# A change to a kernel

A Trainium2 kernel in raw Bass. Each change is traced through the code before it is run; then its result is given, and at the end why.

## The inputs

From the reference program:

~~~python
kernel_name = 'mk_gnn_ffn_d2_gnn_r32_cc86c4'
~~~

The reference program's inputs, by name, type and shape:

~~~text
x: float32 [256, 512]
src: int32 [4352]
dst: int32 [4352]
edge_attr_512: float32 [4352, 512]
L0_gnn_W: float32 [512, 512]
L0_gnn_b: float32 [512]
L0_gnn_diffusion_weights: float32 [4]
L0_ffn_Wr: float32 [512, 4]
L0_ffn_br: float32 [4]
L0_ffn_Wgate: float32 [4, 512, 4]
L0_ffn_bgate: float32 [4, 4]
L0_ffn_W1: float32 [16, 512, 64]
L0_ffn_W3: float32 [16, 512, 64]
L0_ffn_W2: float32 [16, 64, 512]
L1_gnn_path_coeffs: float32 [64]
L1_gnn_path_indices: int32 [64, 3]
L1_ffn_controller: float32 [512, 16, 4]
L1_ffn_f1: float32 [512, 16, 4, 32]
L1_ffn_f2: float32 [16, 4, 32, 512]
~~~

## The kernel

This version passes the check below. Parts that the changes do not touch are left out, as marked.

~~~python
import concourse.bass as bass
from concourse import mybir
from contextlib import ExitStack
def graph_and_experts(nc, x, src, dst, edge, gnn_w, gnn_b, diff_w, wr, br, wgate, bgate,
                      w1, w3, w2, coef, paths, ctrl, f1, f2, out):
    F32, BF16, I32 = mybir.dt.float32, mybir.dt.bfloat16, mybir.dt.int32
    ALU, ACT, AX = mybir.AluOpType, mybir.ActivationFunctionType, mybir.AxisListType
    P = 128
    N, D = x.shape
    H = N // P
    KC = D // P
    E = src.shape[0]
    T = E // P
    NP = coef.shape[0]
    U = 32
    NS = D // U
    G = wr.shape[1]
    EX = wgate.shape[1]
    HC = w2.shape[0] // P
    STEPS = diff_w.shape[0] - 1
    TG = 16
    NG = N // TG
    ES = ctrl.shape[1]
    FC = f2.shape[0] // P
    EQ = ES // FC
    FE = P // EQ
    PH = P // TG
    ROWQ = 4
    RQ = P // ROWQ
    EQX = EX // ROWQ
    QF = FC // EQ
    GR = 32 // TG
    NR = P // 32
    BLOCKS = [10, 14, 10]
    FIRST = [0, 10, 24]
    KEPT = [8, 6, 4]
    PT = 4
    PE_TILES = BLOCKS[0]
    PT2 = [k - PT for k in KEPT]
    ROW_PATHS = -(-NP // 3)
    COL_PATHS = -(-NP // 6)
    assert NS ** 6 <= 2 ** 24
    LEAD, REST_LEAD = 6, 11
    NB = len(BLOCKS)
    QT = -(-PE_TILES // 4)
    BMAX = max(BLOCKS)
    LATE = FIRST[2]
    SLOTS = 12
    OWN_SLOTS, XN_SLOTS, PART_SLOTS = 5, 2, 3
    DR = 5
    BEHIND = 14
    DIRECT = [0, 8, 0]
    SPLIT = 8
    KEPT_AT = BLOCKS[2] - KEPT[2] - (BLOCKS[2] - SPLIT)
    OH_A, OH_B = 7, 9
    STEP_W = N + 2
    assert sum(BLOCKS) == T and STEPS == 3
    with ExitStack() as ctx:
        def sb(name, shape, dt=F32):
            return ctx.enter_context(nc.sbuf_tensor(name, shape, dt))
        def sem(name):
            return ctx.enter_context(nc.semaphore(name))
        psum = ctx.enter_context(nc.psum_tensor("psum", [P, 8 * 512], F32))
        bank = [psum[:, i * 512:(i + 1) * 512] for i in range(8)]
        def path_sums(k):
            return psum[:, 4 * 512:].rearrange("p (s e) -> p s e", e=PT * U)[:, bass.ds(k, 1), :].rearrange("p o e -> p (o e)")
        def more_sums(b, k):
            n = PT2[b] * U
            return psum[:, 0:NS * n].rearrange("p (s e) -> p s e", e=n)[:, bass.ds(k, 1), :].rearrange("p o e -> p (o e)")
        xs = sb("xs", [P, H, D])
        xn = sb("xn", [P, H, D])
        edges = sb("edges", [P, T, D])
        src_t = sb("src_t", [P, H, PE_TILES * P], BF16)
        xn_rows = nc.dram_tensor("xn_rows", [N, D], F32, kind="Internal").ap()
# ... lines 75 to 94 left out
        def extra_slots(room, n):
            return room[:, 0:n * BMAX * U].rearrange("p (s t u) -> p s t u", s=n, u=U)
# ... lines 97 to 101 left out
        def slot(n):
            return slots[n % SLOTS]
        def direct(b, p):
            return p < DIRECT[b]
        def carve(base, dt_size=4):
# ... lines 107 to 124 left out
        take = carve(big[:, :])
        w_sb = take([KC, D])
        w1_sb = take([KC, w1.shape[1]])
        w3_sb = take([KC, w3.shape[1]])
        w2_sb = take([HC, D])
        src_oh = take([T, N], BF16)
# ... lines 131 to 144 left out
        take = carve(late)
        xnT = take([KC, N])
        bias_b = take([D])
        eye = take([H, N])
        adj = take([H, N])
        cur = take([H, D])
        cmat = take([H, N])
        link_b = take([H, N], BF16)
# ... lines 153 to 156 left out
        series, series2 = (xparts[:, k].rearrange("p h d -> p (h d)").bitcast(F32).rearrange("p (h n) -> p h n", h=H)
                           for k in range(2))
        src_bc = carve(small)([PE_TILES * P], BF16)
        rest = carve(small)([H, D])
        take = carve(late)
        take([KC, N])
        hT = take([HC, N])
        gate = [take([N]), take([N])]
# ... lines 165 to 168 left out
        dw_b = take([STEPS + 1])
        route_bias = take([G + EX])
        tw_sb = take([H * EX])
        w_cat = take([KC, G + EX])
        take = carve(edges[:, 0:LATE, :].rearrange("p t f -> p (t f)"))
        f1_sb = take([KC, f1.shape[1]])
        f2_lo = take([6, D])
        ctrl_sb = take([KC, ES])
        f2_hi = carve(late)([FC - 6, D])
        take = carve(big[:, :])
        set_of, row_sets, row_group = take([EQ]), take([P // EQ]), take([PH])
        group_of, pair_of = take([PH]), take([GR])
        set_wide, group_wide = take([P]), take([P])
        xnT2 = take([KC, N])
        logit = take([P])
        top = take([PH])
        permT = take([P])
        permT_b = take([P], BF16)
        perm_r = take([H, FC, GR, EQ])
        yT = take([KC, FC, NG * EQ])
        back = take([H, QF, P])
        hid_x = take([2, EQ, P])
        hid_bd = take([FC, NG * EQ])
        made_rows = take([QF, H, D])
        def load_words(engine, lo, n):
            regs = [engine.alloc_register(f"{engine.engine.name}_word{load_words.made + i}") for i in range(n)]
            load_words.made += n
            engine.load(regs, path_w[0:1, lo:lo + n])
            return [engine.snap(r, donate=True, min_val=0, max_val=NS ** 6 - 1) for r in regs]
        load_words.made = 0
        def moved(engine, value, top):
            reg = engine.alloc_register(f"{engine.engine.name}_moved{load_words.made}")
            load_words.made += 1
            engine.reg_mov(reg, value)
            return engine.snap(reg, donate=True, min_val=0, max_val=top)
        def move_word(engine, words, i):
            words[i] = moved(engine, words[i], NS ** 6 - 1)
        def column(word, field):
            v = word
            if field:
                v = v // NS ** field
            if field < 5:
                v = v % NS
            return nc.s_assert_within(v, 0, NS - 1,
                                      skip_runtime_bounds_check_because="segment numbers are below the segments")
        def segment(ap, seg):
            return ap.rearrange("p t (s u) -> p t s u", u=U)[:, :, bass.ds(seg, 1), :].rearrange("p t o u -> p t (o u)")
        def first_column(words, p):
            return column(words[p % ROW_PATHS], 2 * (p // ROW_PATHS))
        def out_column(words, p):
            return column(words[p % ROW_PATHS], 2 * (p // ROW_PATHS) + 1)
        def single_column(words, p):
            return column(words[p // 6], p % 6)
        def scatter_order(b):
            tiles = [FIRST[b] + i % BLOCKS[b] for i in range(KEPT[b], KEPT[b] + BLOCKS[b])]
            return [(FIRST[b] + i, t) for i, t in enumerate(tiles)]
        def tile_sums(b, t):
            i = t - FIRST[b]
            return kept_sums[b][:, i, :] if i < KEPT[b] else rest_sums[b][:, i - KEPT[b], :]
        def scatter_paths(b):
            n = BLOCKS[b - 1] if b else 0
            return [1 + i * (NP - 4) // n for i in range(n)]
        scatter_tile = {n: t for b in range(NB) for n, t in scatter_order(b)}
        split_tiles = [t for _, t in scatter_order(NB - 1)][BLOCKS[NB - 1] - SPLIT:]
        def gather_bank(t):
            return bank[(0, 1, 2, 4, 5, 6, 7, 3)[t % 8]]
        def copied_before(t):
            return (t + 1) // 2
        def sum_banks(b):
            return [4, 5, 6, 7] + list(range(PT2[b]))
        def banks_before(b):
            return sum(len(sum_banks(i)) for i in range(b))
        def rows_bank(q, h):
            return bank[(6, 7, 0, 1, 2, 3, 4, 5)[H * q + h]]
        def f2_sb(c):
            return f2_lo[:, c, :] if c < 6 else f2_hi[:, c - 6, :]
# ... lines 245 to 249 left out
        made = sem("made")
        const = sem("const")
        chain = sem("chain")
        var_ready, root_ready = sem("var_ready"), sem("root_ready")
# ... lines 254 to 256 left out
        shift_v, shift_a = sem("shift_v"), sem("shift_a")
        h_ps, h_ready = sem("h_ps"), sem("h_ready")
        bc_ps, bc_copied, src_made = sem("bc_ps"), sem("bc_copied"), sem("src_made")
        cnt_ps, link_ready, sym_ps, adj_ready = (sem(n) for n in ("cnt_ps", "link_ready", "sym_ps", "adj_ready"))
        cmat_ready, s2_ps, s3_ps, series_ready, series2_ready = (
            sem(n) for n in ("cmat_ready", "s2_ps", "s3_ps", "series_ready", "series2_ready"))
# ... lines 263 to 285 left out
        def by_vector(t):
            return t % 3 == 2
        def halves(ap):
            return ap.rearrange("(h p) f -> p h f", p=P)
        def rows(ap):
            return ap.rearrange("(c p) n -> p c n", p=P)
        edge_v = edge.rearrange("(p t) f -> p t f", p=P)
        @block.sync
        def _(sp):
# ... lines 295 to 297 left out
            sp.dma_start(w_sb, rows(gnn_w)).then_inc(w_in, 16)
            sp.dma_start(bias_b, gnn_b.rearrange("(o n) -> o n", o=1).broadcast_to([P, D])).then_inc(bias_in, 16)
            sp.dma_start(dw_b, diff_w.rearrange("(o n) -> o n", o=1).broadcast_to([P, STEPS + 1])).then_inc(bias_in, 16)
            sp.dma_start(route_bias[:, 0:G], br.rearrange("(o n) -> o n", o=1).broadcast_to([P, G])).then_inc(small_in, 16)
# ... lines 302 to 320 left out
            w = f1.shape[1] // 2
            for i in range(2 * KC):
                sp.wait_ge(mults, NP * (NB - 1) + 4 + 5 * i)
                sp.dma_start(f1_sb[:, i // 2, i % 2 * w:(i % 2 + 1) * w], rows(f1)[:, i // 2, i % 2 * w:(i % 2 + 1) * w])\
# ... lines 325 to 335 left out
        def _(pool):
            def eye_of(ap, base, made_at):
                pool.wait_ge(made, made_at)
                return nc.gpsimd.affine_select(out=ap, in_=ap, compare_op=ALU.not_equal, fill=1.0, base=base,
                                               pattern=[[-1, ap.shape[-1]]], channel_multiplier=1)
            nc.gpsimd.memset(ident[:], 0.0).then_inc(made, 1)
            nc.gpsimd.memset(ident_b, 0.0).then_inc(made, 1)
            nc.gpsimd.memset(eye, 0.0).then_inc(made, 1)
            nc.gpsimd.memset(zero_b[:], 0.0).then_inc(const, 1)
            nc.gpsimd.iota(iota_w[:], pattern=[[1, STEP_W]], base=0, channel_multiplier=0,
                           allow_small_or_imprecise_dtypes=True).then_inc(const, 1)
            nc.gpsimd.iota(node_id[:], pattern=[[P, H]], base=0, channel_multiplier=1,
                           allow_small_or_imprecise_dtypes=True).then_inc(const, 1)
            nc.gpsimd.memset(eps[:], 1e-5).then_inc(const, 1)
            eye_of(ident[:], 0, 1).then_inc(const, 1)
            eye_of(ident_b, 0, 2).then_inc(const, 1)
            for h in range(H):
                eye_of(eye[:, h, :], P * h, 3).then_inc(const, 1)
            pool.wait_ge(xn_ready, 2 * H)
            nc.gpsimd.memset(spread, 0.0).then_inc(made, 1)
# ... lines 356 to 360 left out
            def gather_rows(b):
                if b == 1:
                    pool.wait_ge(xn_out, 16 * H)
                else:
                    pool.wait_ge(mults, NP * (b - 1))
                for i in range(BLOCKS[b]):
                    nc.gpsimd.indirect_dma_start(
                        out=x1g[b % 2][:, i, :], out_offset=None, in_=xn_rows,
                        in_offset=bass.IndirectOffsetOnAxis(ap=idx_i[:, 0, FIRST[b] + i:FIRST[b] + i + 1], axis=0))\
                        .then_inc(row_in[b], 16)
# ... lines 371 to 385 left out
        def _(act):
            def root_of_variance(n, h):
                act.wait_ge(var_ready, H * n + h + 1)
                nc.scalar.activation(root[:, h:h + 1], mv[:, h, 1:2], ACT.Sqrt, bias=eps[:]).then_inc(root_ready, 1)
            def copy_xnT(stage, to):
                act.wait_ge(xnT_ps, 2 * stage + 1)
                nc.scalar.activation(to[:, 0:2, :].rearrange("p c n -> p (c n)"), bank[0], ACT.Copy)\
                    .then_inc(xnT_ready, 1)
            act.wait_ge(const, 4)
            def copy_broadcast(lo, hi):
                for q in range(lo, hi):
                    n = min(4, PE_TILES - 4 * q) * P
                    act.wait_ge(bc_ps, q + 1)
                    nc.scalar.activation(src_bc[:, q * 512:q * 512 + n], bank[6 + q % 2][:, 0:n], ACT.Copy)\
                        .then_inc(bc_copied, 1)
            nc.scalar.activation(root[:, H:H + 1], eps[:], ACT.Sqrt)
            scalar_tiles = [t for t in range(T) if not by_vector(t)]
            def make_steps(lo, hi):
                for t in scalar_tiles[lo:hi]:
                    nc.scalar.activation(steps[:, t, :], iota_w[:], ACT.Sign, bias=idx_f[:, 2, t:t + 1], scale=-1.0)\
                        .then_inc(steps_a, 1)
# ... lines 407 to 442 left out
            def copy_gathered(t):
                act.wait_ge(gat_ps, t + 1)
                nc.scalar.activation(x1g[0][:, t, :], gather_bank(t), ACT.Copy).then_inc(gathered, 1)
            def one_hot(n):
                if n >= DR:
                    act.wait_ge(scattered, n - DR + 1)
                nc.scalar.activation(dst_oh[:, n % DR, :], dst_ohb[:, scatter_tile[n], :], ACT.Copy).then_inc(dst_made, 1)
            def scattered_at(n):
                b = max(i for i in range(NB) if FIRST[i] <= n)
                return NP * (b + 1) + scatter_paths(b + 1)[n - FIRST[b]]
# ... lines 453 to 517 left out
            kept_banks = len(sum_banks(NB - 1))
            for i in range(SPLIT + 1):
                if i == KEPT_AT:
                    act.wait_ge(block_out, banks_before(NB))
                if i < SPLIT:
                    nc.scalar.activation(sum_parts[:, i, 0, :], tile_sums(NB - 1, split_tiles[i]), ACT.Copy).then_inc(hi_done, 1)
                if i:
                    act.wait_ge(left_done, i)
                    nc.scalar.activation(sum_parts[:, i - 1, 1, :], tile_sums(NB - 1, split_tiles[i - 1]), ACT.Copy)\
                        .then_inc(mid_done, 1)
                    if i < KEPT_AT:
                        copy_sums(NB - 1, (i - 1) * kept_banks // (KEPT_AT - 1), i * kept_banks // (KEPT_AT - 1))
            def keep_x3(h):
                act.wait_ge(xn_ready, 3 * H + h + 1)
                nc.scalar.activation(xs[:, h, :], bank[2 + h], ACT.Copy).then_inc(x3_ready, 1)
            for h in range(H):
                root_of_variance(3, h)
            keep_x3(0)
            copy_xnT(2, xnT2)
            keep_x3(1)
            for i in range(0, H * NR, 2):
                act.wait_ge(y_ps, i + 1)
                nc.scalar.activation(yT[:, :, :, 8 * i:8 * i + 8].rearrange("p k c n -> p (k c) n"),
                                     bank[i].rearrange("p (a n) -> p a n", n=GR * EQ), ACT.Copy).then_inc(y_even, 1)
            def keep_hidden(k):
                act.wait_ge(hidT_ps, k + 1)
                nc.scalar.activation(hid_bd[:, 8 * k:8 * k + 8, :].rearrange("p c n -> p (c n)"), bank[4 + k], ACT.Copy)\
                    .then_inc(bd_made, 1)
            keep_hidden(0)
            for q in range(QF):
                if q == 1:
                    keep_hidden(1)
                act.wait_ge(rows_ps, H * q + 1)
                nc.scalar.activation(made_rows[:, q, 0, :], rows_bank(q, 0), ACT.Copy).then_inc(rows_h0, 1)
        @block.vector
        def _(dve):
            links = [0]
            lns = [0]
            def link(ins):
                links[0] += 1
                ins.then_inc(chain, 1)
                dve.wait_ge(chain, links[0])
            def variance(h, of=xs[:]):
                link(nc.vector.bn_stats(out=stats[:, h, :], in_=of[:, h, :]))
                nc.vector.bn_aggr(out=mv[:, h, :], in_=stats[:, h, :]).then_inc(var_ready, 1)
            def normalise(h, of=xs[:]):
                lns[0] += 1
                dve.wait_ge(root_ready, lns[0])
                link(nc.vector.reciprocal(rstd[:, h:h + 1], root[:, h:h + 1]))
                nc.vector.tensor_scalar(xn[:, h, :], of[:, h, :], mv[:, h, 0:1], rstd[:, h:h + 1],
                                        ALU.subtract, ALU.mult).then_inc(xn_ready, 1)
            def copy_xnT(stage, to):
                dve.wait_ge(xnT_ps, 2 * stage + 2)
                nc.vector.tensor_copy(to[:, 2:4, :].rearrange("p c n -> p (c n)"), bank[1]).then_inc(xnT_ready, 1)
            def one_hots(lo, hi):
                for t in range(lo, hi):
                    nc.vector.tensor_scalar(src_oh[:, t, :], iota_b, idx_f[:, 0, t:t + 1], None, ALU.is_equal)\
                        .then_inc(onehot, 1)
                    if by_vector(t):
                        nc.vector.tensor_scalar(steps[:, t, :], iota_w[:], idx_f[:, 2, t:t + 1], None, ALU.is_le)\
                            .then_inc(steps_v, 1)
            def dst_one_hots(lo, hi):
                for t in range(lo, hi):
                    nc.vector.tensor_scalar(dst_ohb[:, t, :], iota_b, idx_f[:, 1, t:t + 1], None, ALU.is_equal)\
                        .then_inc(dst_hot, 1)
            dve.wait_ge(idx_in, 32)
            nc.vector.tensor_copy(src_b, idx_i[:, 0]).then_inc(idx_ready, 1)
            nc.vector.tensor_scalar(idx_f[:, 2], idx_i[:, 1], 0.5, None, ALU.add).then_inc(idx_ready, 1)
            nc.vector.tensor_copy(idx_f[:, 0:2], idx_i).then_inc(idx_ready, 1)
            dve.wait_ge(idx_ready, 3)
            dve.wait_ge(const, 3)
            one_hots(0, OH_A)
            dve.wait_ge(x_in, 16)
            for h in range(H):
                variance(h)
            one_hots(OH_A, OH_B)
            for h in range(H):
                normalise(h)
            one_hots(OH_B, T)
            dve.wait_ge(cnt_ps, 1)
            nc.vector.tensor_copy(shifted[:, 1, :], bank[5][:, 1:N + 1]).then_inc(shift_v, 1)
            for h in range(H):
                dve.wait_ge((shift_a, shift_v)[h], 1)
                nc.vector.tensor_tensor(link_b[:, h, :], bank[4 + h][:, 0:N], shifted[:, h, :], ALU.is_gt)\
                    .then_inc(link_ready, 1)
            def src_one_hots(lo, hi):
                for q in range(lo, hi):
                    n = min(4, PE_TILES - 4 * q) * P
                    dve.wait_ge(bc_copied, q + 1)
                    for h in range(H):
                        nc.vector.tensor_scalar(src_t[:, h, q * 512:q * 512 + n], src_bc[:, q * 512:q * 512 + n],
                                                node_id[:, h:h + 1], None, ALU.is_equal).then_inc(src_made, 1)
            dve.wait_ge(bias_in, 32)
            src_one_hots(0, 1)
            dve.wait_ge(sym_ps, 1)
            for h in range(H):
                last = nc.vector.scalar_tensor_tensor(out=adj[:, h, :], in0=bank[0][:, h * N:(h + 1) * N], scalar=0.5,
                                                      in1=eye[:, h, :], op0=ALU.is_gt, op1=ALU.add,
                                                      accum_out=rsum[:, h, :])
                last.then_inc(adj_ready, 1)
            dve.wait_ge(adj_ready, H)
            link(nc.vector.tensor_scalar(rsum, rsum, 1.0, None, ALU.max))
            link(nc.vector.reciprocal(rinv, rsum))
            for h in range(H):
                nc.vector.tensor_scalar(cmat[:, h, :], adj[:, h, :], rinv[:, h, :], None, ALU.mult).then_inc(cmat_ready, 1)
            link(nc.vector.tensor_scalar(series2, adj, dw_b[:, 2:3], None, ALU.mult))
            nc.vector.tensor_scalar(series, adj, dw_b[:, 1:2], None, ALU.mult).then_inc(chain, 1)
            nc.vector.tensor_scalar(w0sum, rsum, dw_b[:, 0:1], None, ALU.mult).then_inc(chain, 1)
            links[0] += 2
            dve.wait_ge(chain, links[0])
            for h in range(H):
                link(nc.vector.scalar_tensor_tensor(out=series[:, h, :], in0=eye[:, h, :], scalar=w0sum[:, h, :],
                                                    in1=series[:, h, :], op0=ALU.mult, op1=ALU.add))
            dve.wait_ge(h_ps, 1)
            nc.vector.tensor_tensor(cur[:, 0, :], bank[2], bias_b, ALU.add).then_inc(h_ready, 1)
            src_one_hots(1, 2)
            dve.wait_ge(s2_ps, 1)
            for h in range(H):
                nc.vector.scalar_tensor_tensor(out=series2[:, h, :], in0=bank[1][:, h * N:(h + 1) * N], scalar=dw_b[:, 3:4],
                                               in1=series2[:, h, :], op0=ALU.mult, op1=ALU.add).then_inc(series2_ready, 1)
            dve.wait_ge(h_ps, 2)
            nc.vector.tensor_tensor(cur[:, 1, :], bank[3], bias_b, ALU.add).then_inc(h_ready, 1)
            src_one_hots(2, 3)
            dve.wait_ge(s3_ps, 1)
            for h in range(H):
                nc.vector.tensor_tensor(series[:, h, :], series[:, h, :], bank[4][:, h * N:(h + 1) * N], ALU.add)\
                    .then_inc(series_ready, 1)
            for h in range(H):
                dve.wait_ge(relu_done, h + 1)
                link(nc.vector.tensor_tensor(xs[:, h, :], xs[:, h, :], xn[:, h, :], ALU.add))
                variance(h)
            for h in range(H):
                normalise(h)
            copy_xnT(1, xnT)
            dve.wait_ge(small_in, 16 * 5)
            R = H * (1 + G)
            sm = [0]
            def room(n):
                v = small[:, sm[0]:sm[0] + n]
                sm[0] += n
                return v
            prob = room(R * G)
            p2 = prob.rearrange("p (r k) -> p r k", k=G)
            dve.wait_ge(logit_ps, 1)
            link(nc.vector.tensor_tensor(prob.rearrange("p (h k) -> p h k", h=H),
                                         bank[6][:, 0:R * G].rearrange("p (h k) -> p h k", h=H),
                                         route_bias.rearrange("p (o k) -> p o k", o=1).broadcast_to([P, H, G + EX]), ALU.add))
            mx = room(R).rearrange("p (r o) -> p r o", o=1)
            link(nc.vector.tensor_reduce(mx, p2, AX.X, ALU.max))
            nc.vector.tensor_tensor(p2, p2, mx.broadcast_to([P, R, G]), ALU.subtract).then_inc(route_in, 1)
            dve.wait_ge(exp_done, 1)
            link(nc.vector.tensor_reduce(mx, p2, AX.X, ALU.add))
            link(nc.vector.reciprocal(mx, mx))
            link(nc.vector.tensor_tensor(p2, p2, mx.broadcast_to([P, R, G]), ALU.mult))
            def pairs():
                return room(R * G * G).rearrange("p (r i j) -> p r i j", i=G, j=G)
            gt, eq = pairs(), pairs()
            low = room(G * G).rearrange("p (i j) -> p i j", j=G)
            for i in range(G):
                for j in range(G):
                    last = nc.vector.memset(low[:, i, j:j + 1], 1.0 if j < i else 0.0)
            link(last)
            pj = p2.rearrange("p r (o k) -> p r o k", o=1).broadcast_to([P, R, G, G])
            pi = p2.rearrange("p r (k o) -> p r k o", o=1).broadcast_to([P, R, G, G])
            link(nc.vector.tensor_tensor(gt, pj, pi, ALU.is_gt))
            link(nc.vector.tensor_tensor(eq, pj, pi, ALU.is_equal))
            link(nc.vector.tensor_tensor(
                eq.rearrange("p r i j -> p r (i j)"), eq.rearrange("p r i j -> p r (i j)"),
                low.rearrange("p (o i) j -> p o (i j)", o=1).broadcast_to([P, R, G * G]), ALU.mult))
            link(nc.vector.tensor_tensor(gt, gt, eq, ALU.add))
            rank = room(R * G).rearrange("p (r k) -> p r k", k=G)
            link(nc.vector.tensor_reduce(rank.rearrange("p r (k o) -> p r k o", o=1), gt, AX.X, ALU.add))
            first, second = (room(R * G).rearrange("p (r k) -> p r k", k=G) for _ in range(2))
            s1, s2, keep = (room(R).rearrange("p (r o) -> p r o", o=1) for _ in range(3))
            link(nc.vector.scalar_tensor_tensor(out=first, in0=rank, scalar=0.0, in1=p2, op0=ALU.is_equal, op1=ALU.mult))
            link(nc.vector.scalar_tensor_tensor(out=second, in0=rank, scalar=1.0, in1=p2, op0=ALU.is_equal, op1=ALU.mult))
            link(nc.vector.tensor_reduce(s1, first, AX.X, ALU.add))
            link(nc.vector.tensor_reduce(s2, second, AX.X, ALU.add))
            link(nc.vector.tensor_tensor(keep, s1, s2, ALU.add))
            link(nc.vector.tensor_scalar(keep, keep, 0.9, None, ALU.is_le))
            link(nc.vector.tensor_tensor(s2, s2, keep, ALU.mult))
            link(nc.vector.tensor_tensor(second, second, keep.broadcast_to([P, R, G]), ALU.mult))
            link(nc.vector.tensor_tensor(first, first, second, ALU.add))
            link(nc.vector.scalar_tensor_tensor(out=s1, in0=s1, scalar=1e-9, in1=s2, op0=ALU.add, op1=ALU.add))
            link(nc.vector.reciprocal(s1, s1))
            link(nc.vector.tensor_tensor(first, first, s1.broadcast_to([P, R, G]), ALU.mult))
            tw = tw_sb.rearrange("p (h g k) -> p h g k", h=H, g=G)
            fh = first.rearrange("p (h r) k -> p h r k", h=H)
            for h in range(H):
                nc.vector.scalar_tensor_tensor(
                    out=tw[:, h], in0=fh[:, h, 0, :].rearrange("p (k o) -> p k o", o=1).broadcast_to([P, G, G]),
                    scalar=float(G) ** -0.5, in1=fh[:, h, 1:, :], op0=ALU.mult, op1=ALU.mult).then_inc(tw_ready, 1)
            def pack_paths():
                def part(lo, n):
                    return path_w[:, lo:lo + n].rearrange("o (n k) -> o n k", k=1)
                dve.wait_ge(path_in, 16)
                for field in range(1, 6):
                    for at, count, every in ((0, ROW_PATHS, 2), (ROW_PATHS, COL_PATHS, 1), (ROW_PATHS + COL_PATHS, COL_PATHS, 1)):
                        if every == 2:
                            of, k0, k = [range(f // 2 * count, min(f // 2 * count + count, NP)) for f in (0, field)], 0, (0, 2)[field % 2]
                        else:
                            of, k0 = [range(f, NP, 6) for f in (0, field)], 1 if at == ROW_PATHS else 2
                            k = k0
                        first, more = of
                        n = len(more)
                        last = nc.vector.scalar_tensor_tensor(
                            out=part(at, n), in0=path_i[:, more.start:more.stop:more.step, k:k + 1], scalar=float(NS ** field),
                            in1=part(at, n) if field > 1 else path_i[:, first.start:first.stop:first.step, k0:k0 + 1],
                            op0=ALU.mult, op1=ALU.add)
                        last.then_inc(packed if field == 5 else chain, 1)
                    if field < 5:
                        links[0] += 3
                        dve.wait_ge(chain, links[0])
            def hidden(c):
                dve.wait_ge(gated, c + 1)
                nc.vector.tensor_tensor(hT[:, c, :], gate[c % 2], bank[2 + c % 4][:, N:2 * N], ALU.mult).then_inc(hid, 1)
            for c in range(HC):
                if c == 2:
                    dve.wait_ge(twT_ps, 1)
                    for j in range(ROWQ):
                        nc.vector.tensor_copy(twT[j * RQ:j * RQ + EX, :], bank[7][0:EX, 0:N]).then_inc(twT_ready, 1)
                hidden(c)
                if c == 0:
# ... lines 741 to 748 left out
            for h in range(H):
                dve.wait_ge(down_ps, h + 1)
                nc.vector.tensor_tensor(xs[:, h, :], xs[:, h, :], bank[2 + h], ALU.add).then_inc(x2_ready, 1)
                dve.wait_ge(x2_ready, h + 1)
                variance(h)
# ... lines 754 to 769 left out
            def multiply(n):
# ... lines 771 to 794 left out
                nc.vector.tensor_tensor(v, segment(xg[:, 0:tiles, :], first_column(words[b], p)), v, ALU.mult).then_inc(mults, 1)
            def add(n):
                b, p = divmod(n, NP)
                if p == 0:
                    dve.wait_ge(mults, n + 1)
                    dve.wait_ge(cleared[b], 1 if b < NB - 1 else BLOCKS[b] - KEPT[b])
                if n:
                    dve.wait_ge(sums, n)
                v = segment(rest_sums[b], out_column(words[b], p))
                nc.vector.tensor_tensor(v, v, slot(n)[:, KEPT[b]:BLOCKS[b], :], ALU.add).then_inc(sums, 1)
            multiply(0)
            for n in range(NP * NB):
                if n + 1 < NP * NB:
                    multiply(n + 1)
                add(n)
            for i in range(SPLIT + 1):
                if i < SPLIT:
                    v = tile_sums(NB - 1, split_tiles[i])
                    dve.wait_ge(hi_done, i + 1)
                    nc.vector.tensor_tensor(v, v, sum_parts[:, i, 0, :], ALU.subtract).then_inc(left_done, 1)
                if i:
                    dve.wait_ge(mid_done, i)
                    nc.vector.tensor_tensor(sum_parts[:, i - 1, 2, :], tile_sums(NB - 1, split_tiles[i - 1]),
                                            sum_parts[:, i - 1, 1, :], ALU.subtract).then_inc(lo_done, 1)
            dve.wait_ge(mults, NP * NB)
            def fold(to, of, k):
                return nc.vector.tensor_reduce(to.rearrange("p (e o) -> p e o", o=1), of.rearrange("p (a e) -> p e a", e=k), AX.X,
                                               ALU.add)
            def count_runs(to, of, k):
                return nc.vector.tensor_reduce(to.rearrange("p (e o) -> p e o", o=1), of.rearrange("p (e a) -> p e a", e=k), AX.X,
                                               ALU.add)
            link(fold(set_of, ident[:], EQ))
            link(count_runs(row_sets, ident[:], P // EQ))
            link(fold(row_group, row_sets, PH))
            link(count_runs(group_of, ident[:], PH))
            fold(pair_of, group_of, GR).then_inc(row_masks, 1)
            nc.vector.tensor_copy(set_wide.rearrange("p (e f) -> p e f", f=FE),
                                  set_of.rearrange("p (e o) -> p e o", o=1).broadcast_to([P, EQ, FE])).then_inc(row_masks, 1)
            nc.vector.tensor_copy(group_wide.rearrange("p (g t) -> p g t", t=TG),
                                  row_group.rearrange("p (g o) -> p g o", o=1).broadcast_to([P, PH, TG])).then_inc(row_masks, 1)
            x3 = psum[:, 2 * 512:4 * 512].rearrange("p (h d) -> p h d", h=H)
            for h in range(H):
                dve.wait_ge(half_done, h + 1)
                variance(h, x3)
            for h in range(H):
                normalise(h, x3)
            copy_xnT(2, xnT2)
            dve.wait_ge(sel_ready, 3)
            dve.wait_ge(lg_ps, 1)
            link(nc.vector.scalar_tensor_tensor(out=logit, in0=tie[:], scalar=1e-6 / (TG - 1), in1=bank[4][:, 0:P],
                                                op0=ALU.mult, op1=ALU.add))
            lg = logit.rearrange("p (g t) -> p g t", t=TG)
            tp = top.rearrange("p (g o) -> p g o", o=1)
            link(nc.vector.tensor_reduce(tp, lg, AX.X, ALU.max))
            nc.vector.tensor_tensor(permT.rearrange("p (g t) -> p g t", t=TG), lg, tp.broadcast_to([P, PH, TG]), ALU.is_equal)\
                .then_inc(perm_ready, 1)
            dve.wait_ge(perm_ready, 1)
            nc.vector.tensor_copy(permT_b, permT).then_inc(perm_ready, 1)
            dve.wait_ge(row_masks, 3)
            dve.wait_ge(pt_ps, 1)
            for k in range(GR):
                nc.vector.tensor_scalar(perm_r[:, :, :, k, :].rearrange("p h c e -> p (h c) e"),
                                        bank[5][:, 0:P].rearrange("p (c e) -> p c e", e=EQ), pair_of[:, k:k + 1], None, ALU.mult)\
                    .then_inc(bd_ready, 1)
            for i in range(1, H * NR, 2):
                dve.wait_ge(y_ps, i + 1)
                nc.vector.tensor_copy(yT[:, :, :, 8 * i:8 * i + 8].rearrange("p k c n -> p (k c) n"),
                                      bank[i].rearrange("p (a n) -> p a n", n=GR * EQ)).then_inc(y_odd, 1)
            for h in range(H):
                dve.wait_ge(pf_ps, h + 1)
                nc.vector.tensor_tensor(
                    back[:, h], bank[h].rearrange("p (a n) -> p a n", n=P),
                    group_wide.rearrange("p (a n) -> p a n", a=1).broadcast_to([P, QF, P]), ALU.mult).then_inc(back_ready, 1)
            for k in range(2):
                dve.wait_ge(in_ps, k + 1)
                nc.vector.scalar_tensor_tensor(
                    out=hid_x[:, k], in0=bank[2 + k].rearrange("p (a n) -> p a n", n=P), scalar=0.0,
                    in1=set_wide.rearrange("p (a n) -> p a n", a=1).broadcast_to([P, EQ, P]),
                    op0=ALU.max, op1=ALU.mult).then_inc(hid_made, 1)
            for q in range(QF):
                dve.wait_ge(rows_ps, H * q + 2)
                nc.vector.tensor_copy(made_rows[:, q, 1, :], rows_bank(q, 1)).then_inc(rows_h1, 1)
            for h in range(H):
                dve.wait_ge(res_ps, h + 1)
                nc.vector.tensor_tensor(xs[:, h, :], xs[:, h, :], bank[6 + h], ALU.add).then_inc(fin, 1)
        @block.tensor
        def _(pe):
            mm = nc.tensor.matmul
            def keep_warm(to, n):
                for _ in range(n):
                    mm(to[:, 0:N], zero_b[:], iota_b, start=True, stop=True)
            def transpose_xn(stage):
                for h in range(H):
                    if stage:
                        keep_warm(bank[5], ((29, 2), (18, 2))[stage - 1][h])
                    pe.wait_ge(xn_ready, H * (stage if stage < 2 else 3) + h + 1)
                    for kc in range(KC):
                        last = nc.tensor.transpose(bank[kc // 2][:, (kc % 2) * N + h * P:(kc % 2) * N + (h + 1) * P],
                                                   xn[:, h, kc * P:(kc + 1) * P], ident[:])
                        if h == H - 1 and kc % 2 == 1:
                            last.then_inc(xnT_ps, 1)
                if stage:
                    keep_warm(bank[5], 8)
                    pe.wait_ge(xnT_ready, 2 * (stage + 1))
            pe.wait_ge(const, 4 + 2 + H)
            keep_warm(bank[3], 10)
            pe.wait_ge(idx_ready, 1)
            def broadcast(q):
                if q >= 2:
                    pe.wait_ge(bc_copied, q - 1)
                for t in range(4 * q, min(4 * q + 4, PE_TILES)):
                    last = mm(bank[6 + q % 2][:, (t % 4) * P:(t % 4 + 1) * P], src_b[:, t:t + 1].broadcast_to([P, P]),
                              ident_b, start=True, stop=True)
                last.then_inc(bc_ps, 1)
            def count(lo, hi):
                for t in range(lo, hi):
                    pe.wait_ge(onehot, t + 1)
                    if by_vector(t):
                        pe.wait_ge(steps_v, sum(by_vector(i) for i in range(t + 1)))
                    else:
                        pe.wait_ge(steps_a, sum(not by_vector(i) for i in range(t + 1)))
                    for h in range(H):
                        last = mm(bank[4 + h][:, 0:STEP_W], src_oh[:, t, h * P:(h + 1) * P], steps[:, t, :],
                                  start=t == 0, stop=t == T - 1)
                if hi == T:
                    last.then_inc(cnt_ps, 1)
            for q in range(2):
                broadcast(q)
            count(0, OH_B)
            transpose_xn(0)
            for q in range(2, QT):
                broadcast(q)
            def project(h, lo, hi):
                for kc in range(lo, hi):
                    last = mm(bank[2 + h], xnT[:, kc, h * P:(h + 1) * P], w_sb[:, kc, :], start=kc == 0, stop=kc == KC - 1)
                if hi == KC:
                    last.then_inc(h_ps, 1)
            def square(to, left, right, done, ready):
                for h in range(H):
                    for c in range(H):
                        pe.wait_ge(ready, c + 1)
                        last = mm(to[:, h * N:(h + 1) * N], left[:, c, h * P:(h + 1) * P], right[:, c, :],
                                  start=c == 0, stop=c == H - 1)
                last.then_inc(done, 1)
            count(OH_B, 18)
            pe.wait_ge(xnT_ready, 2)
            pe.wait_ge(w_in, 16)
            project(0, 0, 1)
            count(18, 26)
            project(0, 1, 2)
            count(26, T)
            project(0, 2, 3)
            pe.wait_ge(link_ready, H)
            for h in range(H):
                for c in range(H):
                    o = bank[0][:, h * N + c * P:h * N + (c + 1) * P]
                    mm(o, ident_b, link_b[:, h, c * P:(c + 1) * P], start=True, stop=False)
                    last = mm(o, link_b[:, c, h * P:(h + 1) * P], ident_b, start=False, stop=True)
            last.then_inc(sym_ps, 1)
            project(0, 3, KC)
            project(1, 0, 1)
            square(bank[1], adj, cmat, s2_ps, cmat_ready)
            project(1, 1, KC)
            square(bank[4], cmat, series2, s3_ps, series2_ready)
            pe.wait_ge(h_ready, H)
            pe.wait_ge(bc_copied, QT)
            for h in range(H):
                for c in range(H):
                    pe.wait_ge(series_ready, c + 1)
                    last = mm(bank[6 + h], series[:, c, h * P:(h + 1) * P], cur[:, c, :], start=c == 0, stop=c == H - 1)
                last.then_inc(diff_ps, 1)
            transpose_xn(1)
            pe.wait_ge(small_in, 16 * 5)
            for h in range(H):
                for kc in range(KC):
                    last = mm(bank[6][:, h * (G + EX):(h + 1) * (G + EX)], xnT[:, kc, h * P:(h + 1) * P], w_cat[:, kc, :],
                              start=kc == 0, stop=kc == KC - 1)
            last.then_inc(logit_ps, 1)
            pe.wait_ge(w1_in, 16)
            pe.wait_ge(w3_in, 16)
            for c in range(HC):
                if c >= 4:
                    pe.wait_ge(hid, c - 3)
                for n, w in enumerate((w1_sb, w3_sb)):
                    for kc in range(KC):
                        last = mm(bank[2 + c % 4][:, n * N:(n + 1) * N], w[:, kc, c * P:(c + 1) * P], xnT[:, kc, :],
                                  start=kc == 0, stop=kc == KC - 1)
                last.then_inc(up_ps, 1)
                if c == 4:
                    pe.wait_ge(tw_ready, H)
                    for h in range(H):
                        last = nc.tensor.transpose(bank[7][0:EX, h * P:(h + 1) * P], tw_sb[:, h * EX:(h + 1) * EX], ident[:])
                    last.then_inc(twT_ps, 1)
                if c == 5:
                    pe.wait_ge(twT_ready, ROWQ)
                    pe.wait_ge(sel_ready, 1)
                    for i in range(HC // ROWQ):
                        for j in range(ROWQ):
                            last = mm(bank[(0, 1, 6, 7)[j]][:, i * N:(i + 1) * N],
                                      spread[j * RQ:j * RQ + EX, 2 * i:2 * i + 2, :].rearrange("k e n -> k (e n)"),
                                      twT[j * RQ:j * RQ + EX, :], start=True, stop=True)
                            if i == HC // ROWQ - 1:
                                last.then_inc(tw_ps, 1)
            pe.wait_ge(w2_in, 16)
            for h in range(H):
                for c in range(HC):
                    if h == 0 and c % 2 == 0:
                        pe.wait_ge(hid_w, c // 2 + 1)
                    last = mm(bank[2 + h], hT[:, c, h * P:(h + 1) * P], w2_sb[:, c, :], start=c == 0, stop=c == HC - 1)
                last.then_inc(down_ps, 1)
            def gather_part(t, h, k):
                last = mm(gather_bank(t), src_t[:, h, t * P:(t + 1) * P], xparts[:, k, h, :],
                          start=h == 0 and k == 0, stop=h == H - 1 and k == 2)
                if h == H - 1 and k == 2:
                    last.then_inc(gat_ps, 1)
            def gather(t):
                if t % 2 == 0:
                    pe.wait_ge(gathered, copied_before(t - 7))
                else:
                    pe.wait_ge(gathered_odd, (t - 7) // 2)
                for h in range(H):
                    for k in range(3):
                        gather_part(t, h, k)
            def scatter(b, n, t):
                if n == FIRST[b]:
                    pe.wait_ge(sums, NP * (b + 1))
                if t == FIRST[b] or n == 0:
                    pe.wait_ge(block_out, banks_before(b + 1))
                if n == 0:
                    for h in range(H):
                        mm(bank[2 + h], ident[:], xs[:, h, :], start=True, stop=False)
                pe.wait_ge(dst_made, n + 1)
                for h in range(H):
                    last = mm(bank[2 + h], dst_oh[:, n % DR, h * P:(h + 1) * P], tile_sums(b, t), start=False, stop=False)
                last.then_inc(scattered, 1)
            def scatter_split(i):
                pe.wait_ge(lo_done, i + 1)
                for h in range(H):
                    for k in range(3):
                        last = mm(bank[2 + h], dst_ohb[:, split_tiles[i], h * P:(h + 1) * P], sum_parts[:, i, k, :],
                                  start=False, stop=i == SPLIT - 1 and k == 2)
                    if i == SPLIT - 1:
                        last.then_inc(half_done, 1)
            pe.wait_ge(src_made, 2 * QT)
            pe.wait_ge(part_a, 2)
            pe.wait_ge(part_r, 2)
            pe.wait_ge(x2_ready, 1)
            for t in range(8):
                if t == 7:
                    pe.wait_ge(x2_ready, H)
                for k in range(3):
                    gather_part(t, 0, k)
            for k in range(3):
                pe.wait_ge((part_a, part_a, part_r)[k], (3, 4, 4)[k])
                for t in range(8):
                    gather_part(t, 1, k)
            for t in range(8, BLOCKS[0]):
                gather(t)
            pe.wait_ge(packed, 3)
            words = load_words(pe, ROW_PATHS + COL_PATHS, COL_PATHS)
            for b in range(NB):
                scatters = scatter_order(b - 1) if b else []
                scatter_at = scatter_paths(b)
                if b == 0:
                    pe.wait_ge(gathered, copied_before(BLOCKS[0]))
# ... lines 1060 to 1090 left out
            pe.wait_ge(ctrl_in, 16)
            for kc in range(KC):
                for h in range(H):
                    last = mm(bank[4][h * ES:(h + 1) * ES, 0:P], ctrl_sb[:, kc, :], xnT2[:, kc, h * P:(h + 1) * P],
                              start=kc == 0, stop=kc == KC - 1)
            last.then_inc(lg_ps, 1)
            keep_warm(bank[7], 11)
            pe.wait_ge(perm_ready, 1)
            nc.tensor.transpose(bank[5][:, 0:P], permT, ident[:]).then_inc(pt_ps, 1)
            keep_warm(bank[7], 5)
            pe.wait_ge(bd_ready, GR)
            pe.wait_ge(x3_ready, H)
            for h in range(H):
                for kc in range(KC):
                    for r in range(NR):
                        last = mm(bank[NR * h + r][:, kc * P:(kc + 1) * P], xn[32 * r:32 * r + 32, h, kc * P:(kc + 1) * P],
                                  perm_r[32 * r:32 * r + 32, h].rearrange("p c g e -> p (c g e)"), start=True, stop=True)
                        if kc == KC - 1:
                            last.then_inc(y_ps, 1)
            pe.wait_ge(y_even, 1)
# ... lines 1111 to 1118 left out
            pe.wait_ge(y_even, 2)
            keep_warm(bank[2], 10)
            pe.wait_ge(y_even, H * NR // 2)
            pe.wait_ge(y_odd, H * NR // 2)
            pe.wait_ge(f1_in, 16 * 2 * KC)
            def transpose_hidden(k):
                pe.wait_ge(hid_made, k + 1)
                for i in range(EQ):
                    last = nc.tensor.transpose(bank[4 + k][:, i * P:(i + 1) * P], hid_x[:, k, i, :], ident[:])
                last.then_inc(hidT_ps, 1)
            for k in range(2):
                for i in range(EQ):
                    if k and i == EQ // 2:
                        transpose_hidden(0)
                    for kc in range(KC):
                        for j in range(2):
                            c = 8 * k + 2 * i + j
                            last = mm(bank[2 + k][64 * j:64 * j + 64, i * P:(i + 1) * P], yT[:, kc, c, :],
                                      f1_sb[:, kc, c * P:(c + 1) * P], start=kc == 0, stop=kc == KC - 1)
                last.then_inc(in_ps, 1)
            pe.wait_ge(f2_in, 16 * 3)
# ... lines 1140 to 1156 left out
def kernel(**inputs):
# ... lines 1158 to 1161 left out
    E, D, HID = a["L0_ffn_W1"].shape
# ... lines 1163 to 1173 left out
    args = [nc.dram_tensor(f"in_{k}", v.shape, mybir.dt.from_np(v.dtype), kind="ExternalInput").ap()
            for k, v in arrays.items()]
    out = nc.dram_tensor("out", a["x"].shape, mybir.dt.float32, kind="ExternalOutput").ap()
# ... lines 1177 to 1180 left out
~~~

## The check

Each version is built for the chip and then run in the instruction-level simulator with its race detector on. The run must end, and the outputs must be finite and agree with the reference within bounds. A version can fail by a data race, a semaphore race, a deadlock, NaN or inf, wrong values, a read of memory that it has not written, or a refusal by the build. The simulator fills memory that was never written with NaN and refuses most reads of bytes that still belong to an earlier tile.

## Change 1, to the kernel above

~~~diff
--- before.py
+++ after.py
@@ -610,6 +610,7 @@
             dve.wait_ge(bias_in, 32)
             src_one_hots(0, 1)
             dve.wait_ge(sym_ps, 1)
+            dve.wait_ge(const, 4 + 2 + H)
             for h in range(H):
                 last = nc.vector.scalar_tensor_tensor(out=adj[:, h, :], in0=bank[0][:, h * N:(h + 1) * N], scalar=0.5,
                                                       in1=eye[:, h, :], op0=ALU.is_gt, op1=ALU.add,
@@ -628,20 +629,19 @@
             for h in range(H):
                 link(nc.vector.scalar_tensor_tensor(out=series[:, h, :], in0=eye[:, h, :], scalar=w0sum[:, h, :],
                                                     in1=series[:, h, :], op0=ALU.mult, op1=ALU.add))
+            dve.wait_ge(s2_ps, 1)
+            for h in range(H):
+                nc.vector.scalar_tensor_tensor(out=series2[:, h, :], in0=bank[1][:, h * N:(h + 1) * N], scalar=dw_b[:, 3:4],
+                                               in1=series2[:, h, :], op0=ALU.mult, op1=ALU.add).then_inc(series2_ready, 1)
             dve.wait_ge(h_ps, 1)
             nc.vector.tensor_tensor(cur[:, 0, :], bank[2], bias_b, ALU.add).then_inc(h_ready, 1)
-            src_one_hots(1, 2)
-            dve.wait_ge(s2_ps, 1)
-            for h in range(H):
-                nc.vector.scalar_tensor_tensor(out=series2[:, h, :], in0=bank[1][:, h * N:(h + 1) * N], scalar=dw_b[:, 3:4],
-                                               in1=series2[:, h, :], op0=ALU.mult, op1=ALU.add).then_inc(series2_ready, 1)
+            src_one_hots(1, 3)
+            dve.wait_ge(s3_ps, 1)
+            for h in range(H):
+                nc.vector.tensor_tensor(series[:, h, :], series[:, h, :], bank[4][:, h * N:(h + 1) * N], ALU.add)\
+                    .then_inc(series_ready, 1)
             dve.wait_ge(h_ps, 2)
             nc.vector.tensor_tensor(cur[:, 1, :], bank[3], bias_b, ALU.add).then_inc(h_ready, 1)
-            src_one_hots(2, 3)
-            dve.wait_ge(s3_ps, 1)
-            for h in range(H):
-                nc.vector.tensor_tensor(series[:, h, :], series[:, h, :], bank[4][:, h * N:(h + 1) * N], ALU.add)\
-                    .then_inc(series_ready, 1)
             for h in range(H):
                 dve.wait_ge(relu_done, h + 1)
                 link(nc.vector.tensor_tensor(xs[:, h, :], xs[:, h, :], xn[:, h, :], ALU.add))
@@ -896,8 +896,9 @@
                 if stage:
                     keep_warm(bank[5], 8)
                     pe.wait_ge(xnT_ready, 2 * (stage + 1))
-            pe.wait_ge(const, 4 + 2 + H)
-            keep_warm(bank[3], 10)
+            pe.wait_ge(const, 2)
+            keep_warm(bank[3], 6)
+            pe.wait_ge(const, 4 + 2)
             pe.wait_ge(idx_ready, 1)
             def broadcast(q):
                 if q >= 2:
@@ -940,10 +941,8 @@
             pe.wait_ge(xnT_ready, 2)
             pe.wait_ge(w_in, 16)
             project(0, 0, 1)
-            count(18, 26)
-            project(0, 1, 2)
-            count(26, T)
-            project(0, 2, 3)
+            count(18, T)
+            project(0, 1, 3)
             pe.wait_ge(link_ready, H)
             for h in range(H):
                 for c in range(H):
@@ -954,13 +953,14 @@
             project(0, 3, KC)
             project(1, 0, 1)
             square(bank[1], adj, cmat, s2_ps, cmat_ready)
-            project(1, 1, KC)
+            project(1, 1, KC - 1)
             square(bank[4], cmat, series2, s3_ps, series2_ready)
-            pe.wait_ge(h_ready, H)
+            project(1, KC - 1, KC)
             pe.wait_ge(bc_copied, QT)
             for h in range(H):
                 for c in range(H):
                     pe.wait_ge(series_ready, c + 1)
+                    pe.wait_ge(h_ready, c + 1)
                     last = mm(bank[6 + h], series[:, c, h * P:(h + 1) * P], cur[:, c, :], start=c == 0, stop=c == H - 1)
                 last.then_inc(diff_ps, 1)
             transpose_xn(1)
~~~

### Trace

**Step 1. Inventory.**
- Hunk 1, vector: adds `dve.wait_ge(const, 4 + 2 + H)` before the `adj` loop. It touches `const` and `eye`.
- Hunk 2, vector: the `series2` update (bank 1, `s2_ps`, `series2_ready`) moves ahead of `cur[:, 0, :]` (bank 2, `h_ps` 1). `src_one_hots(1, 2)` and `(2, 3)` become `(1, 3)`. The final `series` update (bank 4, `s3_ps`) moves ahead of `cur[:, 1, :]` (bank 3, `h_ps` 2).
- Hunk 3, tensor: `const` 8 becomes `const` 2, 6 warm matmuls into bank 3 instead of 10, then `const` 6.
- Hunk 4, tensor: `count(18, T)` and `project(0, 1, 3)` replace the interleaved pieces.
- Hunk 5, tensor: `project(1, 1, KC - 1)`, then `square(bank[4], ...)`, then `project(1, KC - 1, KC)`. `h_ready` H becomes `h_ready` c + 1 inside the loop.

**Step 2. Sizes.** `bank[0][:, h * N:(h + 1) * N]` with banks of 512 and `xnT[:, 2:4]` copied from one bank fit H = 2, N = 256, KC = 4, D = 512. T is 10 + 14 + 10 = 34, and QT is 3.

**Step 3. Meaning of each `const` value.** On gpsimd the increments follow `zero_b` (1), `iota_w` (2), `node_id` (3), `eps` (4), `ident` (5), `ident_b` (6), `eye` h = 0 (7) and h = 1 (8). All come from one engine. The Trainium skill's GPSIMD page warns that its cores do not wait for each other between instructions, but says a semaphore wait on an instruction covers all eight cores, and the tensor engine page calls each Q7 strict FIFO. So a value of n covers the first n instructions.

**Step 4. Are the warm matmuls fed at `const` 2?** They read `zero_b[:]`, covered by 1, and `iota_b`. The binding of `iota_b` is left out. The vector engine reads it in `one_hots(0, OH_A)` after `const` 3, so it is complete by 3, and the third increment is `node_id`, a different tensor. No printed instruction writes an `iota_b` apart from the `iota_w` iota, so it reads as a view of `iota_w`, covered at 2. They write bank 3 columns 0 to 255 with `start=True`. Nobody reads bank 3 until `project(1)` restarts it at kc = 0 over all 512 columns.

**Step 5. Does anything need more than 6 on the tensor queue?** `broadcast` reads `ident_b` (6) and `transpose_xn(0)` reads `ident[:]` (5). The symmetrising matmuls read `ident_b` and `link_b`. No printed matmul reads `eye`. Its readers are the `adj` loop and the `series` loop on vector. The `adj` loop used to be ordered only through `sym_ps` behind the tensor wait on 8; the new vector wait on 8 sits directly in front of it. The total is exactly 8, so it can be reached, and gpsimd waits only on `made` before those increments. That dependency is replaced rather than lost.

**Step 6. Project pieces.** Row 0 runs kc 0, then 1 and 2, then 3: one start, one stop, `h_ps` = 1. Row 1 runs kc 0, then 1 and 2, then 3: `h_ps` = 2. `count(18, T)` covers tiles 18 to 33; `hi == T` gives the single `cnt_ps`. Its waits on `onehot` reach 34, all issued by vector before its wait on `cnt_ps`.

Bank 3's group stays open while banks 1 and 4 are written. By the Trainium skill's PSUM page a first matmul clears bits only in its own bank, so bank 3's partial sum survives.

**Step 7. Could the queues block each other?** In order:
- Vector raises `cmat_ready` to 2, finishes the `series` seed, then waits `s2_ps`.
- Tensor finishes row 0 (`h_ps` 1), does kc 0 of row 1, passes `cmat_ready` 1 and 2, and gives `s2_ps`. No wait on later vector work.
- Vector gives `series2_ready` 1 and 2, then `h_ready` 1.
- Tensor does kc 1 and 2, then square into bank 4 needing `series2_ready` 2, giving `s3_ps`, then kc 3, giving `h_ps` 2 without another wait.
- Vector does `src_one_hots(1, 3)`, waiting `bc_copied` 2 and 3, then `s3_ps`, `series_ready` 1 and 2, then `h_ps` 2 and `h_ready` 2.

`bc_copied` 3 needs `broadcast(2)`, issued long before on tensor, and a scalar copy. The scalar calls of `copy_broadcast` are in left-out lines. A cycle would need scalar to await first, directly or through tensor, something that vector issues behind this wait, such as `h_ready` 2; no printed line shows this, and tensor is the natural consumer of `cur`.

**Step 8. The diffusion matmuls.** For h = 0, c = 0 the waits are `series_ready` 1 and `h_ready` 1: `series[:, 0]` is final and `cur[:, 0, :]` is written. For c = 1 the values are 2 and 2, covering `series[:, 1]` and `cur[:, 1, :]`. For h = 1 both semaphores already stand at 2. The left operand for h = 1 uses columns of the same rows c. Every read has its producer.

**Step 9. In-place updates on vector.** Does moving `series2` forward expose a stale read? Its first write goes through `link`, waited on before `series`. `dw_b` is covered by `bias_in` 32. The final `series` update reads bytes written by linked instructions in the seed loop, each followed by a `chain` wait. `cur`, `src_t` and `series` do not feed each other, so exchanging them changes no value.

**Step 10. PSUM conflicts.**
- Bank 1: vector reads after `s2_ps`; the tensor queue writes it again in `transpose_xn(1)`, after `series2_ready` 2 and later waits.
- Bank 2: read for `cur[:, 0]` while tensor writes banks 3 and 4. Its next writes follow `h_ready` 2.
- Bank 4: the square starts after `link_ready` 2, so vector's link reads are over, and scalar's `shift_a` copy precedes them. Vector reads it after `s3_ps` while tensor writes bank 3, then bank 6.
- Bank 3: vector reads after `h_ps` 2 and `up` matmuls reuse it much later, behind `h_ready` 2.
- Banks 6 and 7: `pe.wait_ge(bc_copied, QT)` remains.
- Bank 5: the warm matmuls of `transpose_xn(1)` come after `link_ready` 2.

**Step 11. Longer lifetimes.** `w_sb` and `xnT` are now read by `project(1, 3, 4)` after `s3_ps`. `xnT` is rewritten by `copy_xnT(1, xnT)`, behind the second transposes on tensor's in-order matmuls. A DMA over `w_sb` that waits only on `s3_ps` would race, but lines 302 to 320 are left out and nothing printed suggests it. `bias_b`, read later now, shares bytes with `hT`, which vector writes after `gated`; that chain passes through the diffusion and hence `h_ready` 2.

**Step 12. Forecast.** No fault follows from printed lines. The riskiest new access is vector's read of `eye`, no longer protected through tensor; `dve.wait_ge(const, 4 + 2 + H)` closes it. Next is `cur[:, 1, :]`, closed by `pe.wait_ge(h_ready, c + 1)` at c = 1. The residual risk is a left-out wait around `w_sb` or `copy_broadcast`. The version is expected to pass.

Verdict before the run: it passes the check (chance of passing: 91 in 100).

### Result

The version passed the check. It also gave the right result on a Trainium2 chip.

## Why change 1 passed

A near version failed with a data race:

~~~text
RaceCondition: Single-core race (core 0)
READ(edges) without proper synchronization with prior op WRITE(edges) which is Pool instruction #15, but this READ is only synchronized with Pool instructions through #14.
Prior Instruction I-132 :  PL TensorScalarAffineSelect out=[dt.float32@edges_set+13824:[[17408, 128], [1, 256]]] in=[R[Pool_val_1065353216_133], dt.float32@edges_set+13824:[[17408, 128], [1, 256]]] base=0 pattern=[[-1, 256]] channel_multiplier=1 compare_op=AluOpType.not_equal fill_value=nan  update:S[const]++1
[cut]
~~~

From that version to this one:

~~~diff
--- before.py
+++ after.py
@@ -611,4 +611,5 @@
             src_one_hots(0, 1)
             dve.wait_ge(sym_ps, 1)
+            dve.wait_ge(const, 4 + 2 + H)
             for h in range(H):
                 last = nc.vector.scalar_tensor_tensor(out=adj[:, h, :], in0=bank[0][:, h * N:(h + 1) * N], scalar=0.5,
~~~

`eye` is where this could most easily have broken. Pool raises `const` to 7 and 8 with `eye_of(eye[:, h, :], P * h, 3)`. Tensor's first wait used to be `pe.wait_ge(const, 4 + 2 + H)`, so `cnt_ps`, which vector awaits first, and then `sym_ps` carried the 8 to vector. Tensor now stops at `pe.wait_ge(const, 4 + 2)`, and vector's own earlier wait is only `const` 3. `dve.wait_ge(const, 4 + 2 + H)` before the `adj` loop restores the order.

The near version lacks only that line. Its message names a write at `edges_set+13824`, 256 wide, updating `const`. By the code `late` is taken to start at 24 * 512 = 12288; `xnT` takes 1024 and `bias_b` 512, giving 13824, which is `eye` for h = 0, the seventh increment. Synchronisation through #14 against a write at #15 fits a wait that ends at 6. The reader is cut off; likely it is the `adj` instruction for h = 0, which reads `eye[:, h, :]`.

The deciding rule comes from code and message: a semaphore wait covers nothing that the incrementing engine issued after the increments it counts, and one passed on through another engine covers no more of that work than that engine had awaited. The other moved reads keep their own waits, such as `pe.wait_ge(h_ready, c + 1)`.

The trace in hindsight. The forecast was right. Step 5 decided it: it saw that `eye` had been protected only through tensor's wait and that the vector wait replaces this; step 12 ranked it as the riskiest access. The near run confirms that ranking. One detail of step 5 is false: `sym_ps` was not the only carrier, since vector's earlier `dve.wait_ge(cnt_ps, 1)` also followed tensor's wait on 8; the conclusion stands, because both now carry only 6. Step 4 guessed that `iota_b` is a view of `iota_w`, whose binding is left out. Step 7 left the place of the scalar `copy_broadcast` calls open, and step 11 the later DMAs over `w_sb`; the pass reports no race or deadlock from any of the three in the simulator. The chip run gave the right result, which alone does not prove that those orders always hold there.

To carry over. When a semaphore wait on one engine is lowered, list every buffer whose increments it no longer covers and find readers and writers on other engines that relied on it through a second semaphore; each must still be ordered behind those increments, for instance by an earlier wait on its own engine for the count that covers its buffer, or by one passed on through another engine.
